# A change to a kernel

A Trainium2 kernel in raw Bass. Each change is traced through the code before it is run; then its result is given, and at the end why.

## The inputs

The reference program's inputs, by name, type and shape:

~~~text
L0_attn_x: float32 [4, 1024, 256]
L0_attn_miu_x: float32 [1, 1, 256]
L0_attn_lam: float32 [5, 1, 1, 256]
L0_attn_A: float32 [256, 160]
L0_attn_Bp: float32 [5, 32, 256]
L0_attn_td_miu: float32 [1, 1, 256]
L0_attn_tdA: float32 [256, 64]
L0_attn_tdB: float32 [64, 256]
L0_attn_u: float32 [4, 64]
L0_attn_Wk: float32 [256, 256]
L0_attn_Wv: float32 [256, 256]
L0_attn_Wr: float32 [256, 256]
L0_attn_Wo: float32 [256, 256]
L0_attn_Wg1: float32 [256, 160]
L0_attn_Wg2: float32 [160, 256]
L0_attn_gamma: float32 [256]
L0_attn_beta: float32 [256]
L0_ffn_Wr: float32 [256, 8]
L0_ffn_br: float32 [8]
L0_ffn_W1: float32 [8, 256, 512]
L0_ffn_b1: float32 [8, 512]
L0_ffn_W2: float32 [8, 512, 256]
L0_ffn_b2: float32 [8, 256]
~~~

## The kernel

This version passes the check below. Parts that the changes do not touch are left out, as marked.

~~~python
from contextlib import ExitStack
import numpy as np
import concourse.bass as bass
from concourse import mybir
F32 = mybir.dt.float32
F32R = mybir.dt.float32r
I32 = mybir.dt.int32
U32 = mybir.dt.uint32
ALU = mybir.AluOpType
ACT = mybir.ActivationFunctionType
AX = mybir.AxisListType
P = 128
NB, T, C = 4, 1024, 256
TOK = NB * T
CC = C // P
HEAD = 64
H2 = P // HEAD
# ... lines 18 to 21 left out
LORA, NS = 32, 5
GR = NS * LORA
TDR = 64
# ... lines 25 to 27 left out
LEAF = 64
LEVELS = [0, 1, 2, 4, 8, 16, 32]
UB = NB // 2
UN = UB * P
# ... lines 32 to 46 left out
ROW = IOTA + P
NROUTE = ROW + NT
# ... lines 49 to 55 stand in the diff
NJ = 2 * NB
NSEG, PITCH, SEG = NB * NS, (NB * (T + 1)) // (NB * NS), 28
SHIFT = [4 + (P * c - 4) % NS for c in range(NCH)]
BASE = [(P * c + NS - f) // NS for c, f in enumerate(SHIFT)]
GSEG = NS * SEG
TC5 = NS * GSEG
GAP = 172
PAD, TAIL = 4, 184
ROWS = NB * (T + 1) + PAD
CSN, CRN = 64, 32
def seq(u, c):
    return 2 * c + u
# ... lines 68 to 71 left out
def program(nc, io):
    with ExitStack() as ctx:
# ... lines 74 to 89 left out
        msk = sb("msk", [P, len(LEVELS), LEAF], U32)
        brr = sb("brr", [P, E])
        S = sb("S", [P, 2, UB * CC, P])
# ... lines 93 to 105 left out
        RK = sb("RK", [P, 4 * COLS])
        R, K = (RK[:, 2 * COLS * k:2 * COLS * (k + 1)].rearrange("p (u c b n) -> p u c b n", u=2, c=CC, b=UB) for k in range(2))
        D = sb("D", [P, 2, 2 * CC * UN])
# ... lines 109 to 112 left out
        AT = sb("AT", [P, 2, H2, CC, UB, P])
        AP_ = sb("AP_", [P, H2, CC, UB, LEAF])
        Ru = sb("Ru", [P, CC, UB, P // LEAF, WIDE])
# ... lines 116 to 120 left out
        rows = sb("rows", [P, 4, C])
        xs, ys = rows[:, 0:2, :], rows[:, 2:4, :]
# ... lines 123 to 133 left out
        LL = ctx.enter_context(nc.psum_tensor("LL", [P, 1024], F32))
        L = [LL[:, 0:512], LL[:, 512:1024]]
        pairs = LL[:, :].rearrange("p (g n) -> p g n", n=LSTEP)
# ... lines 137 to 139 left out
        s = {n: ctx.enter_context(nc.semaphore("s_" + n)) for n in (
            "cv cn c1 c2 w x0 x1 x2 x3 x4 x5 x6 x7 xk ck0 ck1 ck2 z_pool omx bn ag ve rs nm xna xnd tr tc sc lg xx hm h hi lo "
            "four hg hf hc cx ls lgc lgt bst cst wvc ew1 ew2 "
# ... lines 143 to 149 stand in the diff
        def cvec(col, cc):
            return vec[:, col + cc:col + cc + 1]
        def flat(a):
            return a.rearrange("p b n -> p (b n)")
        def flat4(a):
            return a.rearrange("p c b n -> p (c b n)")
        def heads(a):
            return a.rearrange("p (g i) -> p g i", i=HEAD)
        def bcast(a, n):
            return a.rearrange("p (g o) -> p g o", o=1).broadcast_to([a.shape[0], a.shape[1], n])
# ... lines 160 to 165 stand in the diff
        xall = w1[:, 0:NT * C].rearrange("p (n c) -> p n c", n=NT)
        at_row = w2[:, 0:NT * P].rearrange("p (t n) -> p t n", n=P)
# ... lines 168 to 170 left out
        FAT = 2 * CC * NSEG * SEG
# ... lines 172 to 176 left out
        wA4 = D[:, :, :].rearrange("p u n -> p (u n)")[:, 0:CC * GR * 4].rearrange("p (a m) -> p a m", m=P)
# ... lines 178 to 194 left out
        def tokens_of(c, cc, shift):
            at = PAD + cc * ROWS + BASE[c] + shift - 1
            return xnf[:, at:at + NB * (T + 1)].rearrange("p (s n) -> p s n", n=PITCH)[:, :, 0:SEG]
# ... lines 198 to 201 left out
        def first_strips():
            found = []
            for b in range(UB):
                at = [GSEG * (UB * s + b) + SHIFT[0] - (b - s) % NS for s in range(NS)]
                s = 0
                while s < NS:
                    n = 1
                    while s + n < NS and at[s + n] - at[s + n - 1] == (at[s + 1] - at[s]):
                        n += 1
                    found.append((b, at[s], at[s + 1] - at[s] if n > 1 else P, s, n))
                    s += n
            return found
        def first_codes_of(at, step, n):
            return RK[:, at:at + step * n].rearrange("p (s n) -> p s n", n=step)[:, :, 0:P]
# ... lines 216 to 218 left out
        def own_columns(c):
            at = FAT + TC5 * (c % 2) + SHIFT[c]
            return w1[:, at:at + NS * (GSEG - 1)].rearrange("p (i n) -> p i n", i=NS)[:, :, 0:P]
# ... lines 222 to 234 left out
        def totals(u, B):
            at = 0 if B == 1 else sum(COLS // b for b in (1, 2, 4, 8, 16, 32, 64) if b < B)
            return D[:, u, at:at + COLS // B]
# ... lines 238 to 242 left out
        def tensor_program(pe):
# ... lines 244 to 254 left out
            def ln_logits(j):
# ... lines 256 to 258 left out
                for cc in range(CC):
                    for t in range(4):
                        i1 = pe.matmul(LL[LORA * t:LORA * (t + 1), j * P:(j + 1) * P], wrt[:, cc, :], xrow(j, 1)[:, cc, t * P:(t + 1) * P],
                                       start=(cc == 0), stop=(cc == 1), tile_position=(0, LORA * t))
# ... lines 263 to 280 left out
            def codes(c):
# ... lines 282 to 288 left out
                for g in range(NS):
                    for cc in range(CC):
                        for t in range(NB):
                            i1 = pe.matmul(home(c)[LORA * t:LORA * (t + 1), g * GAP:g * GAP + GSEG], wA[:, cc, LORA * g:LORA * (g + 1)],
                                           xxb[c % 2][:, cc, t * GSEG:(t + 1) * GSEG], start=(cc == 0), stop=(cc == 1), tile_position=(0, LORA * t))
# ... lines 294 to 307 left out
            def mixed(u, c, n):
                q = seq(u, c)
                if n == 0:
                    if u:
                        pe.wait_ge(s["cr1"], CRN * (c + 1))
                    elif c:
                        pe.wait_ge(s["cr0"], CRN * c)
                    else:
                        pe.wait_ge(s["cx"], len(first_strips()))
                    if q:
                        pe.wait_ge(s["r"], q)
                    else:
                        pe.wait_ge(s["bst"], 2)
                        pe.wait_ge(s["tc"], NJ)
                elif n == 1:
                    if q:
                        pe.wait_ge(s["tg"], q)
                elif n == 2:
                    pe.wait_ge(s["m"], nth(u, c, 1))
                elif n == 3:
                    pe.wait_ge(s["d"], q + 1)
                else:
                    pe.wait_ge(s["m"], nth(u, c, 3))
                bk = bank(u, c, f"m{n}")
                for cc in range(CC):
                    i1 = pe.matmul(bk[:, cc * UN:(cc + 1) * UN], bst[:, n, cc * P:(cc + 1) * P], cd[:, u, n, :].bitcast(F32R), start=True, stop=True)
                i1.then_inc(s["mm"])
            def decay_down(u, c):
# ... lines 336 to 339 left out
                for cc in range(CC):
                    for b in range(UB):
                        i1 = pe.matmul(bk[TDR * b:TDR * (b + 1), 0:P], tdA[:, cc, :], mixed_in(u, c, 0, cc)[:, b * P:(b + 1) * P],
                                       start=(cc == 0), stop=(cc == 1), tile_position=(0, TDR * b))
                i1.then_inc(s["tA"])
            def decay_up(u, c):
# ... lines 346 to 348 left out
                for cc in range(CC):
                    for h in range(H2):
                        for b in range(UB):
                            rows, at = slice(TDR * b, TDR * (b + 1)), slice(HEAD * h, HEAD * (h + 1))
                            i1 = pe.matmul(both(u, c)[at, b, cc * P:(cc + 1) * P], tdB[rows, cc * P + HEAD * h:cc * P + HEAD * (h + 1)], tw[rows, :],
                                           start=True, stop=True, tile_position=(TDR * b, HEAD * h))
# ... lines 355 to 379 left out
            def gate_down(u, c):
                q = seq(u, c)
                pe.wait_ge(s["x"], nth(u, c, 4))
                pe.wait_ge(s["m"], nth(u, c, 4))
                bk = bank(u, c, "tg")
                for k in range(2):
                    for cc in range(CC):
                        i1 = pe.matmul(bk[:, k * UN:(k + 1) * UN], wg1[:, cc, k * P:(k + 1) * P], mixed_in(u, c, 4, cc), start=(cc == 0), stop=(cc == 1))
                i1.then_inc(s["gm"])
            def first_levels(u, c):
                q = seq(u, c)
                pe.wait_ge(s["k"], q + 1)
# ... lines 392 to 397 stand in the diff
                            at = slice(LEAF * k, LEAF * (k + 1))
                            for h in range(H2):
                                rows = slice(HEAD * h, HEAD * (h + 1))
# ... lines 401 to 432 stand in the diff
                if q:
# ... lines 434 to 436 left out
                for b in range(UB):
                    for cc in range(CC):
                        i1 = pe.transpose(BB[:, b * C + cc * P:b * C + (cc + 1) * P], K[:, u, cc, b, :], ident)
                i1.then_inc(s["kT"])
            def read_out(u, c, b):
                q = seq(u, c)
                if b == 0:
                    if c == NCH - 1:
                        pe.wait_ge(s["gr"], NGROW * (q + 1))
                    pe.wait_ge(s["spread"], q + 1)
                    pe.wait_ge(s["v"], q + 1)
                    if q > 1:
                        pe.wait_ge(s["S_new"], q - 1)
                    if q:
                        pe.wait_ge(s["zc"], q)
                    else:
                        pe.wait_ge(s["z_pool"], 4)
                for cc in range(CC):
                    at = b * C + cc * P
                    pe.matmul(Y[:, at:at + P], R[:, u, cc, b, :], S[:, u, b * CC + cc, :], start=True, stop=False)
                    for h in range(H2):
                        i1 = pe.matmul(Y[:, at + HEAD * h:at + HEAD * (h + 1)], AT[:, u, h, cc, b, :],
                                       V[:, u, b, cc * P + h * HEAD:cc * P + (h + 1) * HEAD], start=False, stop=(h == H2 - 1))
                if b == UB - 1:
                    i1.then_inc(s["y"])
            def state(u, c):
                pe.wait_ge(s["kt"], seq(u, c) + 1)
                for b in range(UB):
                    for cc in range(CC):
                        for h in range(H2):
                            g = b * CC + cc
                            i1 = pe.matmul(BB[HEAD * h:HEAD * (h + 1), g * HEAD:(g + 1) * HEAD],
                                           Kt[:, b, cc * P + HEAD * h:cc * P + HEAD * (h + 1)], V[:, u, b, cc * P + h * HEAD:cc * P + (h + 1) * HEAD],
                                           start=True, stop=True, tile_position=(0, HEAD * h))
                i1.then_inc(s["sm"])
            def gate_up(u, c):
                q = seq(u, c)
                pe.wait_ge(s["tx"], q + 1)
                if not q:
                    pe.wait_ge(s["gx"], 2)
                if c < NCH - 1:
                    pe.wait_ge(s["S_new"], q + 1)
                else:
                    pe.wait_ge(s["o"], q)
                for b in range(UB):
                    pe.matmul(BB[:, b * C:(b + 1) * C], tg[:, u, b * P:(b + 1) * P], wg2[:, :], start=(b == 0), stop=False)
                for b in range(UB):
                    i1 = pe.matmul(BB[:, b * C:(b + 1) * C], tgx[:, u, b * P:(b + 1) * P], wg2x[:, :], start=False, stop=(b == UB - 1))
                i1.then_inc(s["gg"])
            def gated_back(u, c):
                pe.wait_ge(s["z"], seq(u, c) + 1)
                for b in range(UB):
                    for cc in range(CC):
                        i1 = pe.transpose(Y[:, b * C + cc * P:b * C + (cc + 1) * P], z[:, b, cc * P:(cc + 1) * P], ident)
                i1.then_inc(s["zt"])
            def output(u, c):
                pe.wait_ge(s["zc"], seq(u, c) + 1)
                for b in range(UB):
                    for cc in range(CC):
                        i1 = pe.matmul(BB[:, b * C:(b + 1) * C], zT[:, b, cc * P:(cc + 1) * P], wo[:, cc, :], start=(cc == 0), stop=(cc == 1))
                i1.then_inc(s["om"])
# ... lines 498 to 525 left out
            def half(h):
# ... lines 527 to 539 left out
                read_out(u, c, 0)
                read_out(u, c, 1)
# ... lines 542 to 544 left out
                    down(fa)
# ... lines 546 to 572 stand in the diff
            for j in range(NJ):
# ... lines 574 to 595 left out
            gate_down(0, 0)
            pe.wait_ge(s["ls"], 1)
            pe.wait_ge(s["step"], 6)
            first_levels(0, 0)
# ... lines 600 to 620 stand in the diff
            key_back(0, 0)
# ... lines 622 to 625 left out
            read_out(0, 0, 0)
            read_out(0, 0, 1)
            decay_up(0, 1)
# ... lines 629 to 652 stand in the diff
            c = NCH - 1
            first_levels(1, c)
# ... lines 655 to 682 stand in the diff
        def vector_program(dve):
            def moments(j):
                st, mv, rs, nm = moments_of(j)
# ... lines 686 to 696 left out
                dve.tensor_scalar(rs, mv[:, :, 1], EPS_LN, None, ALU.add).then_inc(s["ve"])
            def normalise(j):
                st, mv, rs, nm = moments_of(j)
                dve.wait_ge(s["rs"], j + 1)
                dve.scalar_tensor_tensor(nm, mv[:, :, 0], -1.0, rs, ALU.mult, ALU.mult).then_inc(s["nm"])
                for t in (2, 3):
                    i1 = dve.tensor_scalar(xtok[:, 4 * j + t, :], xall[:, 4 * j + t, :], mv[:, t, 0:1], rs[:, t:t + 1], ALU.subtract, ALU.mult)
                i1.then_inc(s["xnd"])
            def shifted(c):
                for cc in range(CC):
                    dve.wait_ge(s["sc"], CC * (c + 1) + cc + 1)
                    i1 = dve.scalar_tensor_tensor(codes_in(c, cc), tokens_of(c, cc, 0), cvec(MX, cc), codes_in(c, cc), ALU.mult, ALU.add)
                i1.then_inc(s["xx"])
# ... lines 710 to 716 left out
            def first_low():
                for k, (b, at, step, s0, n) in enumerate(first_strips()):
                    dve.wait_ge(s["hc"], k + 1)
                    rows = first_rows(b, s0, n)
                    dve.scalar_tensor_tensor(rows.bitcast(F32R), rows, con[:, LOW:LOW + 1], first_codes_of(at, step, n), ALU.mult, ALU.add).then_inc(s["cx"])
# ... lines 722 to 731 left out
            def weights():
# ... lines 733 to 735 left out
                at = slice(2 * LORA, 4 * LORA)
                dve.tensor_tensor(bst[at, :, :], braw[at, :, :], bst[at, :, :].bitcast(F32), ALU.subtract).then_inc(s["bst"])
            def centred():
                mwv = small[:, 48:56]
                wv3 = wv[:, :, :].rearrange("p c (h i) -> p (c h) i", i=HEAD)
# ... lines 741 to 743 left out
                dve.tensor_scalar(mwv, mwv, 1.0 / HEAD, None, ALU.mult).then_inc(s["cst"])
# ... lines 745 to 747 left out
                at = slice(2 * LORA, 4 * LORA)
                dve.tensor_tensor(wg2x[at, :], raw[at, :], wg2x[at, :].bitcast(F32), ALU.subtract).then_inc(s["gx"])
                dve.wait_ge(s["cst"], 2)
                dve.tensor_tensor(wv3, wv3, bcast(mwv, HEAD), ALU.subtract).then_inc(s["wvc"])
# ... lines 752 to 841 left out
            def mixed(u, c, n):
                q = seq(u, c)
                dve.wait_ge(s["mm"], nth(u, c, n))
                dve.wait_ge(s["ba"], q + 1)
                if n == 0:
                    if q:
                        dve.wait_ge(s["rm"], q)
                elif n == 1:
                    if q:
                        dve.wait_ge(s["gm"], q)
                elif n == 2:
                    if q:
                        dve.wait_ge(s["vm"], q)
                elif n == 3:
                    dve.wait_ge(s["tA"], q + 1)
                else:
                    dve.wait_ge(s["km"], q + 1)
                bk = bank(u, c, f"m{n}")
                for cc in range(CC):
                    i1 = dve.scalar_tensor_tensor(
                        mixed_in(u, c, n, cc), bk[:, cc * UN:(cc + 1) * UN], cvec(LAM + CC * n, cc),
                        ba[:, cc, :, :].rearrange("p b n -> p (b n)"), ALU.add, ALU.mult)
                i1.then_inc(s["m"])
            def added(u, c, n):
                dve.wait_ge(s["m"], nth(u, c, n))
                buf = mixture(u, c, n)
                dve.tensor_tensor(buf, buf, xunit(u, c, 1), ALU.add).then_inc(s["x"])
            def key(u, c):
# ... lines 870 to 873 left out
                    dve.wait_ge(s["kT"], q - 1)
# ... lines 875 to 881 stand in the diff
                    dve.wait_ge(s["spread"], q)
                to = AP_[:, :, :, :, :].rearrange("p h c b n -> p (h c b) n")
                if li == 0:
                    m = msk[:, 0:1, :].broadcast_to([P, GROUPS * UB, LEAF])
                    dve.copy_predicated(to, m, pairs[:, :, 0:LEAF]).then_inc(s["a"])
# ... lines 887 to 904 stand in the diff
                tt = totals(u, B).rearrange("p (n h) -> p n h", h=2)
                r2 = flat4(R[:, u]).rearrange("p (n h t) -> p n h t", h=2, t=B)[:, :, 1, :]
                k2 = flat4(K[:, u]).rearrange("p (n h t) -> p n h t", h=2, t=B)[:, :, 0, :]
                dve.tensor_tensor(r2, r2, bcast(tt[:, :, 0], B), ALU.mult)
                dve.tensor_tensor(k2, k2, bcast(tt[:, :, 1], B), ALU.mult)
                dve.tensor_tensor(totals(u, 2 * B), tt[:, :, 0], tt[:, :, 1], ALU.mult).then_inc(s["gr"])
# ... lines 911 to 918 stand in the diff
                dve.wait_ge(s["gr"], NGROW * (q + 1))
                tot_ = D[:, u, CHUNK_TOT:CHUNK_TOT + CC * UB]
                for h in range(H2):
                    rows = slice(HEAD * h, HEAD * (h + 1))
                    Sh = S[rows, u, :, HEAD * h:HEAD * (h + 1)].rearrange("p (b c) i -> p c b i", b=UB)
                    for cc in range(CC):
                        i1 = dve.tensor_tensor(Sh[:, cc], Sh[:, cc], bcast(tot_[rows, cc * UB:(cc + 1) * UB], HEAD), ALU.mult)
                i1.then_inc(s["S_dec"])
            def add_state(u, c):
# ... lines 928 to 930 left out
                for h in range(H2):
                    rows = slice(HEAD * h, HEAD * (h + 1))
                    Sh = S[rows, u, :, HEAD * h:HEAD * (h + 1)]
                    i1 = dve.tensor_tensor(Sh, Sh, heads(BB[rows, 0:UB * CC * HEAD]), ALU.add)
                i1.then_inc(s["S_new"])
            def variance(u, c):
# ... lines 937 to 940 left out
                dve.tensor_scalar(gv, gv, 1.0 / HEAD, EPS_GN, ALU.mult, ALU.add).then_inc(s["gv"])
            def normed(u, c):
# ... lines 943 to 946 left out
                dve.tensor_tensor(heads(flat(yn)), heads(Y[:, :]), bcast(gy, HEAD), ALU.mult).then_inc(s["yg"])
            def affine(u, c):
                q = seq(u, c)
                dve.wait_ge(s["yg"], q + 1)
                dve.tensor_tensor(yn[:, :, :], yn[:, :, :], gab[:, 0:1, :].broadcast_to([P, UB, C]), ALU.mult).then_inc(s["ym"])
                dve.wait_ge(s["ym"], q + 1)
                dve.tensor_tensor(yn[:, :, :], yn[:, :, :], gab[:, 1:2, :].broadcast_to([P, UB, C]), ALU.add).then_inc(s["yb"])
# ... lines 954 to 968 left out
            def half(h):
# ... lines 970 to 973 left out
                added(u, c + 1, 0)
                gate_terms(*v)
                mixed(u, c + 1, 1)
                added(u, c + 1, 1)
                mixed(u, c + 1, 2)
# ... lines 979 to 1004 stand in the diff
            dve.wait_ge(s["cv"], 16)
# ... lines 1006 to 1018 left out
            added(0, 0, 0)
            mixed(0, 0, 1)
            added(0, 0, 1)
# ... lines 1022 to 1025 left out
            shifted(1)
            added(0, 0, 2)
# ... lines 1028 to 1031 left out
            added(0, 0, 3)
            mixed(0, 0, 4)
            low_codes(1)
            added(0, 0, 4)
            shifted(2)
            totals_of_tiles()
            mixed(1, 0, 0)
# ... lines 1039 to 1065 stand in the diff
            gate_terms(1, 0)
            mixed(0, 1, 1)
            slots()
            low_codes(4)
            shifted(5)
            added(0, 1, 1)
            mixed(0, 1, 2)
            places_of_tiles()
            low_codes(5)
            shifted(6)
# ... lines 1076 to 1124 stand in the diff
            affine(1, c)
            gated(1, c)
            expert_out(LAST[3])
        def scalar_program(act):
            def normalise(j):
                st, mv, rs, nm = moments_of(j)
                act.wait_ge(s["nm"], j + 1)
                for t in range(2):
                    i1 = act.activation(xtok[:, 4 * j + t, :], xall[:, 4 * j + t, :], ACT.Identity, bias=nm[:, t:t + 1], scale=rs[:, t:t + 1])
                i1.then_inc(s["xna"])
            def columns(j):
                act.wait_ge(s["tr"], j + 1)
                for cc in range(CC):
                    i1 = act.activation(xrow(j, 1)[:, cc, :], pair_of(j)[cc][:, :], ACT.Copy)
                i1.then_inc(s["tc"])
            def scaled(c):
# ... lines 1141 to 1144 left out
                for cc in range(CC):
                    act.activation(codes_in(c, cc), tokens_of(c, cc, 1), ACT.Copy, scale=omx[:, cc:cc + 1]).then_inc(s["sc"])
            def scaled_half(u):
# ... lines 1148 to 1150 left out
                for cc in range(CC):
                    act.activation(half_of(codes_in(0, cc), u), half_of(tokens_of(0, cc, 1), u), ACT.Copy, scale=omx[:, cc:cc + 1]).then_inc(s["sc"])
            def four_copies():
                act.wait_ge(s["c1"], 48)
                act.activation(wA4.rearrange("p a (o n) -> p a o n", n=LORA),
                               wA.rearrange("p c (g o n) -> p (c g) o n", g=NS, o=1).broadcast_to([P, CC * NS, 4, LORA]), ACT.Copy).then_inc(s["four"])
            def first_codes():
# ... lines 1158 to 1162 left out
                for b, at, step, s0, n in first_strips():
                    act.activation(first_rows(b, s0, n).bitcast(F32R), first_codes_of(at, step, n), ACT.Copy).then_inc(s["hc"])
            def codes(c):
# ... lines 1166 to 1173 left out
                act.activation(codes_hl[c % 3][:, 0, :, :].bitcast(F32R), own_columns(c), ACT.Copy).then_inc(s["hi"])
            def logits_kept():
                act.wait_ge(s["lg"], NJ)
                act.activation(lgT, LL[:, :], ACT.Copy).then_inc(s["lgc"])
            def counted():
                act.wait_ge(s["cnt"], 1)
                for n in range(2):
                    i1 = act.activation(flat(res[:, 1, :, :])[:, 256 * n:256 * (n + 1)], L[1][:, 256 * n:256 * (n + 1)], ACT.Copy)
# ... lines 1182 to 1191 left out
                act.activation(tw[:, :], bank(u, c, "tw")[:, 0:P], ACT.Tanh).then_inc(s["tw"])
            def decay(u, c):
# ... lines 1194 to 1200 stand in the diff
                i1.then_inc(s["d"])
            def value(u, c):
# ... lines 1203 to 1206 left out
                act.activation(flat(V[:, u, :, :]), bank(u, c, "v")[:, :], ACT.Copy).then_inc(s["v"])
            def receptance(u, c):
# ... lines 1209 to 1212 left out
                act.activation(flat4(R[:, u]), bank(u, c, "r")[:, :], ACT.Copy).then_inc(s["r"])
            def gate_down(u, c):
                q = seq(u, c)
                act.wait_ge(s["gm"], q + 1)
                if q > 1:
                    act.wait_ge(s["gg"], q - 1)
                act.activation(tg[:, u, :], bank(u, c, "tg")[:, :], ACT.Tanh).then_inc(s["tg"])
                act.wait_ge(s["tg"], q + 1)
                if q:
                    act.wait_ge(s["tx"], q)
                act.activation(tgh.bitcast(F32R), tg[:, u, UN:2 * UN], ACT.Copy).then_inc(s["th"])
            def bonus(u, c):
# ... lines 1225 to 1238 stand in the diff
            def spread(u, c):
                act.wait_ge(s["a"], NLEV * (seq(u, c) + 1))
                for k in range(P // LEAF):
                    at = slice(LEAF * k, LEAF * (k + 1))
                    i1 = act.activation(AT[at, u, :, :, :, at].rearrange("p h c b n -> p (h c b) n"),
                                        AP_[at, :, :, :, :].rearrange("p h c b n -> p (h c b) n"), ACT.Copy)
                i1.then_inc(s["spread"])
            def key_back(u, c):
# ... lines 1247 to 1250 left out
                act.activation(flat(Kt), BB[:, :], ACT.Copy).then_inc(s["kt"])
            def squares(u, c):
                q = seq(u, c)
                act.wait_ge(s["y"], q + 1)
                if q:
                    act.wait_ge(s["om"], q)
                act.activation(flat(sq), Y[:, :], ACT.Square).then_inc(s["sq"])
            def gated_back(u, c):
                act.wait_ge(s["zt"], seq(u, c) + 1)
                act.activation(flat(zT), Y[:, :], ACT.Copy).then_inc(s["zc"])
            def out(u, c):
                q = seq(u, c)
                act.wait_ge(s["om"], q + 1)
                if c:
                    act.wait_ge(s[f"st{u}"], 16 * c)
                act.activation(flat(res[:, u, :, :]), BB[:, :], ACT.Copy).then_inc(s["o"])
            def last_bias(f):
# ... lines 1268 to 1270 left out
                act.activation(b2t[:, f % 2, :], b2t[:, f % 2, :], ACT.Copy, scale=of_row[:, f, 1:2]).then_inc(s["bp"])
            number = {}
            def tokens(f):
# ... lines 1274 to 1276 left out
                act.activation(xsT[:, :, :].rearrange("p c n -> p (c n)"), FA[:, 0:C], ACT.Copy).then_inc(s["fx"])
                number[f] = act.value_load(expert[0:1, f:f + 1], min_val=0, max_val=E - 1)
            def weights(f):
# ... lines 1280 to 1285 left out
                act.activation(w1s[:, :, :, :].rearrange("p c k n -> p (c k n)"), w1[:, bass.ds(n * (CC * HID), CC * HID)], ACT.Copy).then_inc(s["fw"])
# ... lines 1287 to 1293 left out
            def half(h):
# ... lines 1295 to 1303 left out
                decay_down(u, c + 1)
                if fa is not None:
# ... lines 1306 to 1316 stand in the diff
                    weights(fb + 1)
                receptance(u, c + 1)
# ... lines 1319 to 1333 stand in the diff
            for dst, src in ((wrt, io["Wr"].rearrange("(c p) n -> p c n", p=P)),
                             (wA, io["A"].rearrange("(c p) n -> p c n", p=P)), (brr[:, :], io["br"].partition_broadcast(P))):
                act.dma_start(dst, src).then_inc(s["c1"], 16)
            act.wait_ge(s["z_pool"], 1)
# ... lines 1338 to 1358 left out
            value(0, 0)
            counted()
# ... lines 1361 to 1379 stand in the diff
            decay_down(0, 1)
            codes(5)
            scaled(6)
# ... lines 1383 to 1422 stand in the diff
        def gpsimd_program(pool):
            def inverse_deviation(j):
                rs = moments_of(j)[2]
                pool.wait_ge(s["ve"], j + 1)
                pool.tensor_tensor(rs, rs, mhalf[:, 0:1].broadcast_to([P, 4]), ALU.pow).then_inc(s["rs"])
# ... lines 1428 to 1486 left out
            pool.memset(xnT[:, :, :, 0:1], 0.0).then_inc(s["z_pool"])
            pool.memset(hsT[:, :, :], 0.0).then_inc(s["z_pool"])
            pool.wait_ge(s["z_pool"], 2)
            pool.memset(S[:, :, :, :], 0.0)
            pool.memset(AP_[:, :, :, :, :], 0.0).then_inc(s["z_pool"])
            pool.memset(aT, 0.0).then_inc(s["z_pool"])
            for j in range(NJ):
                inverse_deviation(j)
            pool.memset(aT1, 0.0).then_inc(s["z_pool"])
# ... lines 1496 to 1516 left out
        def sync_program(sp):
# ... lines 1518 to 1532 left out
            def out_is_x(k):
                if k < NCH:
                    at = slice(NB * P * k, NB * P * (k + 1))
                    sp.dma_start(io["out"][at, :], io["x"][at, :]).then_inc(s["out"], 16)
# ... lines 1537 to 1566 left out
            sp.wait_ge(s["z_pool"], 2)
# ... lines 1568 to 1615 left out
def constants():
# ... lines 1617 to 1631 left out
    for n, B in enumerate(LEVELS):
        at = (s == t) if B == 0 else (s // (2 * B) == t // (2 * B)) & (s % (2 * B) < B) & (t % (2 * B) >= B)
# ... lines 1634 to 1659 left out
~~~

## The check

Each version is built for the chip and then run in the instruction-level simulator with its race detector on. The run must end, and the outputs must be finite and agree with the reference within bounds. A version can fail by a data race, a semaphore race, a deadlock, NaN or inf, wrong values, a read of memory that it has not written, or a refusal by the build. The simulator fills memory that was never written with NaN and refuses most reads of bytes that still belong to an earlier tile.

## Change 1, to the kernel above

~~~diff
--- before.py
+++ after.py
@@ -49,7 +49,9 @@
 COLS = CC * UN
 CHUNK_TOT = sum(COLS // B for B in (1, 2, 4, 8, 16, 32, 64))
 NLEV = len(LEVELS)
-NPAIR = NLEV
+NVISIT = 3
+NSAVE = 4
+SAVED = (2, 4, 16, 32)
 WIDE = LEAF + LEAF // 2
 LSTEP = 512 // (CC * UB)
 NGROW = 7
@@ -143,7 +145,7 @@
             "step exp cnt slot att ohp inv back srow drow ex "
             "cr0 cr1 "
             "ba mm m x tA tw tB d km k vm v rm r gm tg th tx gx "
-            "ru lev a gr big spread "
+            "ru lev a gr sv big spread "
             "kT kt y sq S_dec sm S_new gg va gv gy yg ym yb z zt zc om o st0 st1 "
             "xs0 xs1 b20 b21 bp fxt fx fw fhm fh fym fy ys0 ys1 "
             "out").split()}
@@ -160,6 +162,8 @@
         xnT = xnf[:, PAD:PAD + CC * ROWS].rearrange("p (c n) -> p c n", c=CC)[:, :, 0:NB * (T + 1)].rearrange("p c (b t) -> p c b t", b=NB)
         ident = con[:, IDN:IDN + P]
         tgh = con[:, TRI:TRI + UN]
+        rsv = Ru[:, :, :, :, :].rearrange("p c b k n -> p (c b k n)")[:, 0:COLS].rearrange("p (x g n) -> p x g n", x=2, n=LEAF // 2)
+        ksv = [[D[:, u, 0:COLS].rearrange("p (g n) -> p g n", n=LEAF), AT[:, 1 - u].rearrange("p h c b n -> p (h c b) n")[:, :, LEAF:P]] for u in range(2)]
         aT = AT[:, 0].rearrange("p h c b n -> p (h c b n)")
         aT1 = AT[:, 1].rearrange("p h c b n -> p (h c b n)")
         rout = flat(rows)[:, 0:NROUTE]
@@ -392,6 +396,7 @@
                 pe.wait_ge(s["ru"], q + 1)
                 if q:
                     pe.wait_ge(s["big"], q)
+                    pe.wait_ge(s["a"], NLEV * q)
                 for cc in range(CC):
                     for b in range(UB):
                         for k in range(P // LEAF):
@@ -401,32 +406,42 @@
                                 i1 = pe.matmul(pairs[at, (h * CC + cc) * UB + b, 0:WIDE], K[rows, u, cc, b, at], Ru[rows, cc, b, k, :],
                                                start=True, stop=True, tile_position=(HEAD * h, LEAF * k))
                 i1.then_inc(s["lev"])
-            def level(u, c, li):
-                q = seq(u, c)
-                pe.wait_ge(s["a"], NLEV * q + li)
-                pe.wait_ge(s["gr"], NGROW * q + li - 1)
-                B = LEVELS[li]
+            def level(li, at_col, ks, rs):
                 for cc in range(CC):
                     for b in range(UB):
                         for k in range(P // LEAF):
-                            at = slice(LEAF * k, LEAF * (k + 1))
                             for h in range(H2):
                                 rows = slice(HEAD * h, HEAD * (h + 1))
-                                now = R[rows, u, cc, b, at].rearrange("p (n h t) -> p n h t", h=2, t=B)[:, :, 1, :]
-                                i1 = pe.matmul(pairs[at, (h * CC + cc) * UB + b, 0:LEAF // 2], K[rows, u, cc, b, at], now,
-                                               start=True, stop=True, tile_position=(HEAD * h, LEAF * k))
-                i1.then_inc(s["lev"])
-            def block(u, c):
-                q = seq(u, c)
+                                i1 = pe.matmul(pairs[LEAF * k:LEAF * (k + 1), (h * CC + cc) * UB + b, at_col:at_col + LEAF // 2], ks(rows, cc, b, k),
+                                               rs(rows, cc, b, k), start=True, stop=True, tile_position=(HEAD * h, LEAF * k))
+                return i1
+            def saved_level(u, li, at_col):
+                n = SAVED.index(LEVELS[li]) % 2
+                return level(li, at_col, lambda rows, cc, b, k: ksv[u][n][rows, 4 * cc + 2 * b + k, :], lambda rows, cc, b, k: rsv[rows, n, 4 * cc + 2 * b + k, :])
+            def own_level(u, li, at_col):
+                return level(li, at_col, lambda rows, cc, b, k: K[rows, u, cc, b, LEAF * k:LEAF * (k + 1)],
+                             lambda rows, cc, b, k: R[rows, u, cc, b, LEAF * k:LEAF * (k + 1)].rearrange("p (n h t) -> p n h t", h=2, t=LEVELS[li])[:, :, 1, :])
+            def middle_levels(u, c):
+                q = seq(u, c)
+                pe.wait_ge(s["a"], NLEV * q + 2)
+                pe.wait_ge(s["sv"], NSAVE * q + 2)
+                pe.wait_ge(s["gr"], NGROW * q + 3)
+                saved_level(u, 2, 0)
+                saved_level(u, 3, LEAF // 2)
+                own_level(u, 4, WIDE).then_inc(s["lev"])
+            def last_levels(u, c):
+                q = seq(u, c)
+                pe.wait_ge(s["a"], NLEV * q + 5)
+                pe.wait_ge(s["sv"], NSAVE * (q + 1))
                 pe.wait_ge(s["gr"], NGROW * q + 6)
-                pe.wait_ge(s["a"], NLEV * (q + 1))
                 for cc in range(CC):
                     for b in range(UB):
                         for h in range(H2):
                             rows = slice(HEAD * h, HEAD * (h + 1))
-                            i1 = pe.matmul(pairs[0:LEAF, (h * CC + cc) * UB + b, 0:LEAF], K[rows, u, cc, b, 0:LEAF],
-                                           R[rows, u, cc, b, LEAF:P], start=True, stop=True, tile_position=(HEAD * h, 0))
-                i1.then_inc(s["lev"])
+                            pe.matmul(pairs[0:LEAF, (h * CC + cc) * UB + b, 0:LEAF], K[rows, u, cc, b, 0:LEAF],
+                                      R[rows, u, cc, b, LEAF:P], start=True, stop=True, tile_position=(HEAD * h, 0))
+                saved_level(u, 5, LEAF)
+                saved_level(u, 6, WIDE).then_inc(s["lev"])
             def key_back(u, c):
                 q = seq(u, c)
                 pe.wait_ge(s["gr"], NGROW * (q + 1))
@@ -546,27 +561,23 @@
                 key(u, c + 1)
                 if fb is not None:
                     tokens(fb)
-                level(*v, 2)
                 mixed(u, c + 1, 3)
                 value(u, c + 1)
                 if fb is not None:
                     hidden(fb)
-                level(*v, 3)
                 mixed(u, c + 1, 4)
                 receptance(u, c + 1)
-                level(*v, 4)
                 if fb is not None:
                     down(fb)
+                middle_levels(*v)
                 if fc is not None:
                     tokens(fc)
-                level(*v, 5)
                 gate_up(u, c)
                 if fc is not None:
                     hidden(fc)
-                level(*v, 6)
                 gated_back(u, c)
                 gate_down(u, c + 1)
-                block(*v)
+                last_levels(*v)
                 output(u, c)
                 if fc is not None:
                     down(fc)
@@ -600,21 +611,17 @@
             codes(2)
             mixed(1, 0, 1)
             decay_down(1, 0)
-            level(0, 0, 2)
             mixed(1, 0, 2)
             decay_up(1, 0)
-            level(0, 0, 3)
             key(1, 0)
             mixed(1, 0, 3)
-            level(0, 0, 4)
+            middle_levels(0, 0)
             value(1, 0)
             mixed(1, 0, 4)
-            level(0, 0, 5)
             codes(3)
-            level(0, 0, 6)
             receptance(1, 0)
-            block(0, 0)
             gate_down(1, 0)
+            last_levels(0, 0)
             mixed(0, 1, 0)
             codes(4)
             mixed(0, 1, 1)
@@ -629,24 +636,20 @@
             first_levels(1, 0)
             key(0, 1)
             codes(6)
-            level(1, 0, 2)
             mixed(0, 1, 3)
             value(0, 1)
             codes(7)
-            level(1, 0, 3)
             mixed(0, 1, 4)
             receptance(0, 1)
+            middle_levels(1, 0)
             table(0)
             table(1)
-            level(1, 0, 4)
             table(2)
             table(3)
-            level(1, 0, 5)
             gate_up(0, 0)
-            level(1, 0, 6)
             gated_back(0, 0)
             gate_down(0, 1)
-            block(1, 0)
+            last_levels(1, 0)
             output(0, 0)
             for h in range(1, NU - 2):
                 half(h)
@@ -655,28 +658,24 @@
             tokens(LAST[0])
             hidden(LAST[0])
             read_out(0, c, 0)
-            level(1, c, 2)
             read_out(0, c, 1)
             down(LAST[0])
-            level(1, c, 3)
+            middle_levels(1, c)
             tokens(LAST[1])
             gate_up(0, c)
-            level(1, c, 4)
             hidden(LAST[1])
-            level(1, c, 5)
+            gated_back(0, c)
+            output(0, c)
+            last_levels(1, c)
             down(LAST[1])
-            gated_back(0, c)
             tokens(LAST[2])
-            level(1, c, 6)
-            output(0, c)
             hidden(LAST[2])
-            block(1, c)
+            read_out(1, c, 0)
+            read_out(1, c, 1)
             down(LAST[2])
             tokens(LAST[3])
-            read_out(1, c, 0)
-            read_out(1, c, 1)
+            gate_up(1, c)
             hidden(LAST[3])
-            gate_up(1, c)
             down(LAST[3])
             gated_back(1, c)
             output(1, c)
@@ -875,7 +874,7 @@
                 dve.scalar_tensor_tensor(flat4(K[:, u]), D[:, u, 0:COLS], 1.0, bank(u, c, "k")[:, :], ALU.min, ALU.mult).then_inc(s["k"])
             def level(u, c, li):
                 q = seq(u, c)
-                dve.wait_ge(s["lev"], NPAIR * q + max(li, 1))
+                dve.wait_ge(s["lev"], NVISIT * q + (1 if li < 2 else 2 if li < 5 else 3))
                 if li:
                     dve.wait_ge(s["a"], NLEV * q + li)
                 elif q:
@@ -887,18 +886,25 @@
                 else:
                     B = LEVELS[li]
                     n = LEAF // (2 * B)
-                    now = pairs[:, :, LEAF:WIDE] if li == 1 else pairs[:, :, 0:LEAF // 2]
+                    at = {1: LEAF, 2: 0, 3: LEAF // 2, 4: WIDE, 5: LEAF, 6: WIDE}[li]
+                    now = pairs[:, :, at:at + LEAF // 2]
                     to = to.rearrange("p g (n h t) -> p g n h t", h=2, t=B)[:, :, :, 1, :]
                     m = msk[:, li, 0:LEAF // 2].rearrange("p (o n t) -> p o n t", o=1, t=B).broadcast_to([P, GROUPS * UB, n, B])
                     dve.copy_predicated(to, m, now.rearrange("p g (n t) -> p g n t", t=B)).then_inc(s["a"])
-            def grow(u, c, B, i):
-                q = seq(u, c)
+            def grow(u, c, B):
+                q = seq(u, c)
+                i = (1, 2, 4, 8, 16, 32, 64).index(B)
                 if B == 1:
                     dve.wait_ge(s["d"], q + 1)
+                    dve.wait_ge(s["lev"], NVISIT * q + 1)
                 else:
                     dve.wait_ge(s["gr"], NGROW * q + i)
+                if B in SAVED:
+                    dve.wait_ge(s["sv"], NSAVE * q + SAVED.index(B) + 1)
+                if B == 8:
+                    dve.wait_ge(s["lev"], NVISIT * q + 2)
                 if B == LEAF:
-                    dve.wait_ge(s["lev"], NPAIR * (q + 1))
+                    dve.wait_ge(s["lev"], NVISIT * (q + 1))
                 if B == 64 and q > 1:
                     dve.wait_ge(s["S_dec"], q - 1)
                 n = COLS // (2 * B)
@@ -911,8 +917,6 @@
             def levels(u, c, *of):
                 for li in of:
                     level(u, c, li)
-                    if li:
-                        grow(u, c, LEVELS[li], li - 1)
             def decay_state(u, c):
                 q = seq(u, c)
                 dve.wait_ge(s["y"], q + 1)
@@ -979,26 +983,30 @@
                 added(u, c + 1, 2)
                 decay_state(u, c)
                 add_state(u, c)
+                grow(*v, 1)
                 levels(*v, 0, 1)
                 if fa is not None:
                     expert_out(fa)
+                grow(*v, 2)
                 key(u, c + 1)
-                levels(*v, 2)
                 mixed(u, c + 1, 3)
+                grow(*v, 4)
                 added(u, c + 1, 3)
                 variance(u, c)
-                levels(*v, 3)
+                mixed(u, c + 1, 4)
+                added(u, c + 1, 4)
                 normed(u, c)
-                mixed(u, c + 1, 4)
-                levels(*v, 4)
                 if fb is not None:
                     expert_out(fb)
                 affine(u, c)
-                levels(*v, 5)
-                added(u, c + 1, 4)
+                grow(*v, 8)
+                levels(*v, 2, 3)
+                grow(*v, 16)
                 gated(u, c)
-                levels(*v, 6)
-                grow(*v, 64, 6)
+                levels(*v, 4)
+                grow(*v, 32)
+                grow(*v, 64)
+                levels(*v, 5, 6)
                 if fc is not None:
                     expert_out(fc)
             dve.wait_ge(s["z_pool"], 1)
@@ -1039,27 +1047,31 @@
             added(1, 0, 0)
             tiles_of_experts()
             dve.wait_ge(s["z_pool"], 3)
+            grow(0, 0, 1)
             levels(0, 0, 0, 1)
             mixed(1, 0, 1)
+            grow(0, 0, 2)
             added(1, 0, 1)
             mixed(1, 0, 2)
-            levels(0, 0, 2)
+            grow(0, 0, 4)
             added(1, 0, 2)
             low_codes(2)
-            levels(0, 0, 3)
             key(1, 0)
+            grow(0, 0, 8)
             mixed(1, 0, 3)
+            levels(0, 0, 2, 3)
+            grow(0, 0, 16)
+            shifted(3)
             levels(0, 0, 4)
-            shifted(3)
-            levels(0, 0, 5)
+            grow(0, 0, 32)
             added(1, 0, 3)
             mixed(1, 0, 4)
             gate_terms(0, 0)
             added(1, 0, 4)
-            levels(0, 0, 6)
             low_codes(3)
             shifted(4)
-            grow(0, 0, 64, 6)
+            grow(0, 0, 64)
+            levels(0, 0, 5, 6)
             places()
             mixed(0, 1, 0)
             added(0, 1, 0)
@@ -1076,49 +1088,57 @@
             added(0, 1, 2)
             decay_state(0, 0)
             add_state(0, 0)
+            grow(1, 0, 1)
             levels(1, 0, 0, 1)
             key(0, 1)
+            grow(1, 0, 2)
             low_codes(6)
             shifted(7)
-            levels(1, 0, 2)
             mixed(0, 1, 3)
+            grow(1, 0, 4)
             added(0, 1, 3)
             at_rows(0)
             at_rows(1)
             low_codes(7)
             variance(0, 0)
-            levels(1, 0, 3)
             at_rows(2)
             at_rows(3)
             normed(0, 0)
             mixed(0, 1, 4)
+            grow(1, 0, 8)
+            levels(1, 0, 2, 3)
+            affine(0, 0)
+            grow(1, 0, 16)
+            added(0, 1, 4)
             levels(1, 0, 4)
-            affine(0, 0)
-            levels(1, 0, 5)
-            added(0, 1, 4)
+            grow(1, 0, 32)
             gated(0, 0)
-            levels(1, 0, 6)
             experts_of_tiles()
             table()
             rows_of_tiles()
-            grow(1, 0, 64, 6)
+            grow(1, 0, 64)
+            levels(1, 0, 5, 6)
             for h in range(1, NU - 2):
                 half(h)
             c = NCH - 1
             gate_terms(1, c)
+            grow(1, c, 1)
             levels(1, c, 0, 1)
-            levels(1, c, 2)
+            grow(1, c, 2)
+            grow(1, c, 4)
             variance(0, c)
             expert_out(LAST[0])
-            levels(1, c, 3)
+            grow(1, c, 8)
+            levels(1, c, 2, 3)
             normed(0, c)
+            grow(1, c, 16)
+            levels(1, c, 4)
             affine(0, c)
-            levels(1, c, 4)
+            grow(1, c, 32)
             gated(0, c)
-            levels(1, c, 5)
+            grow(1, c, 64)
+            levels(1, c, 5, 6)
             expert_out(LAST[1])
-            levels(1, c, 6)
-            grow(1, c, 64, 6)
             expert_out(LAST[2])
             variance(1, c)
             normed(1, c)
@@ -1194,7 +1214,7 @@
                 q = seq(u, c)
                 act.wait_ge(s["tB"], q + 1)
                 if q > 1:
-                    act.wait_ge(s["gr"], NGROW * (q - 2) + 1)
+                    act.wait_ge(s["lev"], NVISIT * (q - 1))
                 for cc in range(CC):
                     i1 = act.activation(D[:, u, cc * UN:(cc + 1) * UN].rearrange("p (b n) -> p b n", b=UB), both(u, c)[:, :, cc * P:(cc + 1) * P],
                                         ACT.Exp, bias=cvec(TDM, cc))
@@ -1225,14 +1245,26 @@
                 q = seq(u, c)
                 act.wait_ge(s["r"], q + 1)
                 if q:
-                    act.wait_ge(s["lev"], NPAIR * (q - 1) + 1)
+                    act.wait_ge(s["lev"], NVISIT * q)
                 for cc in range(CC):
                     act.activation(Ru[:, cc, :, :, 0:LEAF], R[:, u, cc, :, :].rearrange("p b (k n) -> p b k n", n=LEAF), ACT.Copy, scale=cvec(UU, cc))
                 act.activation(Ru[:, :, :, :, LEAF:WIDE].rearrange("p c b k n -> p (c b k) n"),
                                flat4(R[:, u]).rearrange("p (g n o) -> p g n o", n=LEAF // 2, o=2)[:, :, :, 1], ACT.Copy).then_inc(s["ru"])
+            def saved(u, c, B):
+                q, n = seq(u, c), SAVED.index(B)
+                act.wait_ge(s["gr"], NGROW * q + (1, 2, 4, 8, 16, 32).index(B))
+                if n % 2:
+                    if q:
+                        act.wait_ge(s["y"], q)
+                    else:
+                        act.wait_ge(s["z_pool"], 5)
+                act.activation(ksv[u][n % 2].rearrange("p g (n h t) -> p g n h t", h=2, t=B)[:, :, :, 0, :],
+                               flat4(K[:, u]).rearrange("p (g n h t) -> p g n h t", n=LEAF // (2 * B), h=2, t=B)[:, :, :, 0, :], ACT.Copy)
+                act.activation(rsv[:, n % 2, :, :].rearrange("p g (n t) -> p g n t", t=B),
+                               flat4(R[:, u]).rearrange("p (g n h t) -> p g n h t", n=LEAF // (2 * B), h=2, t=B)[:, :, :, 1, :], ACT.Copy).then_inc(s["sv"])
             def block(u, c):
                 q = seq(u, c)
-                act.wait_ge(s["lev"], NPAIR * (q + 1))
+                act.wait_ge(s["lev"], NVISIT * (q + 1))
                 if q > 1:
                     act.wait_ge(s["y"], q - 1)
                 act.activation(AT[0:LEAF, u, :, :, :, LEAF:P].rearrange("p h c b n -> p (h c b) n"), pairs[0:LEAF, :, 0:LEAF], ACT.Copy).then_inc(s["big"])
@@ -1306,11 +1338,13 @@
                     weights(fa + 1)
                 squares(u, c)
                 decay(u, c + 1)
+                saved(*v, 2)
                 if h == 1:
                     weights(0)
                 if fb is not None:
                     tokens(fb)
                     last_bias(fb)
+                saved(*v, 4)
                 value(u, c + 1)
                 if fb is not None:
                     rectified(fb)
@@ -1319,15 +1353,17 @@
                 if fc is not None:
                     tokens(fc)
                     last_bias(fc)
-                bonus(u, c + 1)
+                saved(*v, 16)
                 if fc is not None:
                     rectified(fc)
+                saved(*v, 32)
                 gated_back(u, c)
                 gate_down(u, c + 1)
                 if fc is not None:
                     weights(fc + 1)
                 block(*v)
                 spread(*v)
+                bonus(u, c + 1)
                 out(u, c)
             act.dma_start(vec[:, :], io["vec"]).then_inc(s["cv"], 16)
             act.dma_start(con[:, :], io["con"]).then_inc(s["cn"], 16)
@@ -1361,19 +1397,23 @@
             receptance(0, 0)
             bonus(0, 0)
             gate_down(0, 0)
+            saved(0, 0, 2)
             codes(2)
             decay_down(1, 0)
+            saved(0, 0, 4)
             scaled(3)
             decay(1, 0)
             value(1, 0)
+            saved(0, 0, 16)
             codes(3)
+            saved(0, 0, 32)
             scaled(4)
             receptance(1, 0)
+            gate_down(1, 0)
             act.wait_ge(s["z_pool"], 4)
             block(0, 0)
+            spread(0, 0)
             bonus(1, 0)
-            gate_down(1, 0)
-            spread(0, 0)
             codes(4)
             scaled(5)
             key_back(0, 0)
@@ -1383,40 +1423,47 @@
             squares(0, 0)
             decay(0, 1)
             codes(6)
+            saved(1, 0, 2)
             scaled(7)
             value(0, 1)
+            saved(1, 0, 4)
             codes(7)
             receptance(0, 1)
-            bonus(0, 1)
+            saved(1, 0, 16)
+            saved(1, 0, 32)
             gated_back(0, 0)
             gate_down(0, 1)
-            act.wait_ge(s["z_pool"], 5)
             block(1, 0)
             spread(1, 0)
+            bonus(0, 1)
             out(0, 0)
             for h in range(1, NU - 2):
                 half(h)
             c = NCH - 1
             tokens(LAST[0])
             last_bias(LAST[0])
+            saved(1, c, 2)
             rectified(LAST[0])
             weights(LAST[1])
+            saved(1, c, 4)
             squares(0, c)
             tokens(LAST[1])
             last_bias(LAST[1])
+            saved(1, c, 16)
             rectified(LAST[1])
+            saved(1, c, 32)
+            gated_back(0, c)
             weights(LAST[2])
-            gated_back(0, c)
+            out(0, c)
+            block(1, c)
+            spread(1, c)
             tokens(LAST[2])
             last_bias(LAST[2])
-            out(0, c)
             rectified(LAST[2])
             weights(LAST[3])
-            block(1, c)
-            spread(1, c)
+            squares(1, c)
             tokens(LAST[3])
             last_bias(LAST[3])
-            squares(1, c)
             rectified(LAST[3])
             gated_back(1, c)
             out(1, c)
~~~

### Trace

1. The hunks in order.
 - Constants: `NPAIR` becomes `NVISIT = 3`, plus `NSAVE = 4` and `SAVED = (2, 4, 16, 32)`.
 - Semaphores: `sv` is added.
 - Views: `rsv` lies over `Ru`; `ksv[u]` lies over `D[:, u, 0:COLS]` and over columns 64:128 of `AT[:, 1 - u]`.
 - PE: `first_levels` also waits on `a`. Six later visits become `middle_levels` and `last_levels`, and the call order changes.
 - DVE: `level` reads new columns. `grow` is separated from `levels` and gains waits on `lev` and `sv`.
 - ACT: `decay` and `bonus` wait on other `lev` counts, `saved` is new, and `bonus`, `gate_down`, `spread` and the tail move.

2. Shapes. `COLS` = 2·256 = 512. `Ru` has 2·2·2·96 = 768 elements per partition, and `rsv` takes 512 = 2·8·32. `ksv[u][0]` is 8·64 = 512 and its index `4 * cc + 2 * b + k` matches the (c b k) order. `ksv[u][1]` has H2·CC·UB = 8 groups of 64. No SBUF is added. ACT writes only SBUF here, and the matmul operands stay F32 in SBUF.

3. PSUM columns. `LSTEP` = 512 // 4 = 128. First visit: 0:96. Middle: level 2 at 0:32, level 3 at 32:64, level 4 at 96:128. Last: block at 0:64, level 5 at 64:96, level 6 at 96:128. The DVE map `{1: LEAF, 2: 0, 3: LEAF // 2, 4: WIDE, 5: LEAF, 6: WIDE}` is the same. Groups 0-3 (h = 0) are in bank 0 and 4-7 (h = 1) in bank 1, so the two row tiles never write one bank. Every matmul is a single start/stop, so a cleared written bit harms no accumulation.

4. Is the right stage of K and R used? `saved` waits `gr` ≥ 7q+1, 2, 4, 5 for B = 2, 4, 16, 32, which are the grows below B. `grow(B)` for these B waits `sv` ≥ 4q+1, 2, 3, 4, so the copy precedes the change. Level 4 (B = 8) reads K and R live after `gr` ≥ 7q+3, and `grow(8)` waits `lev` ≥ 3q+2. The block waits `gr` ≥ 7q+6, and `grow(64)` waits `lev` ≥ 3(q+1). All stages match the old sequence.

5. Are half-written save slots read? Only the h = 0 columns of K are copied, yet the matmul loads all 64. The other columns hold old decays or older data in D, or zeros or older data in AT; `saved(0, 0, 4)` waits `z_pool` ≥ 5, the `aT1` memset (increments: xnT 1, hsT 2, AP_ 3, aT 4, aT1 5). Those output rows have s % 2B ≥ B, where the mask from `constants` is false. The memory is written and the rows are discarded.

6. Slot reuse. `saved(16)` overwrites slot 0, which `saved_level(u, 2, 0)` read. It waits `gr` ≥ 7q+4, signalled by `grow(8)`, itself behind `lev` ≥ 3q+2. Closed, and slot 1 at B = 32 likewise.

7. `rsv` over `Ru`: `grow(1)` waits `lev` ≥ 3q+1, so the first matmuls have read `Ru` before `saved(2)`. The next `bonus` waits `lev` ≥ 3q of its own q, so all three earlier visits are over. D: `grow(1)` is the last printed reader of columns 0:512, since B = 2 totals start at 512 and `CHUNK_TOT` is 1016. The next `decay` for that u waits `lev` ≥ 3(q-1), which is the end of visit set q-2. Closed.

8. Does `ksv[u][1]` destroy a live AT? `AT[:, 1 - u]` belongs to unit q-1, and `saved` waits `y` ≥ q, its read-out. At q = 1, AT[0] is overwritten after `y` ≥ 1. Later `block` rewrites rows 0:64, columns 64:128, and `spread` rows 64:128, columns 64:128. Rows 64:128, columns 0:64 must remain zero and are outside the view. `block` of q+1 waits `lev` ≥ 3(q+2), beyond the reads. Closed.

9. PE against readers of LL. `first_levels` waits `big` ≥ q and `a` ≥ 7q; middle waits `a` ≥ 7q+2; last waits `a` ≥ 7q+5. Thus no PE write meets a DVE or ACT read, disjoint columns included.

10. ACT against DVE. `block` waits `lev` ≥ 3(q+1) and reads `pairs[0:LEAF, :, 0:LEAF]`. DVE `level` 5 and 6 wait for the same count and read 64:128 of the same banks. Previously the block matmul waited `a` ≥ 7(q+1), so those reads were separated. Now nothing orders them; `grow(64)` between them on DVE is time, not an order. The Trainium skill's PSUM page says two engines reading one bank × quadrant together collide on silicon. The columns are disjoint and both are reads, so it is no ordinary data race. Whether the check's detector counts two reads is not shown. This remains open as a risk.

11. Deadlock at the start, q = 0. DVE `grow(1)` needs `lev` 1, and `bonus(0, 0)` precedes it. ACT `saved(2)` gives `sv` 1 and lets `grow(2)` go; `saved(4)` gives 2 and lets `grow(4)` go. PE `middle_levels(0, 0)` needs `a` 2, `sv` 2, `gr` 3, all available, and PE `mixed(1, 0, 3)` before it needs `decay(1, 0)`, ahead on ACT. DVE `grow(8)` goes. `saved(16)` follows `value(1, 0)`, whose PE part follows middle. `shifted(3)` then feeds PE `codes(3)`, ACT `codes(3)` and `saved(32)`, while `grow(32)` comes later on DVE. `gate_down(1, 0)` on PE precedes last, and DVE has issued `added(1, 0, 4)` before `grow(64)`. No cycle.

12. Middle trip, `half`. With q the q of `v`: ACT `decay(u, c + 1)` waits for a `lev` from the preceding half. `saved(*v, 4)` needs `y` ≥ q, already required by `squares`. PE middle comes after `down(fb)`; DVE reaches `grow(*v, 4)` before `expert_out(fb)`. `saved(*v, 16)` follows `tokens(fc)`, which PE issues after middle. `gate_up` needs `S_new`, earlier on DVE. `last_levels` needs level 4 and `grow(32)`, both before DVE stops at `grow(64)`. It advances.

13. Start of unit (1, 0): `saved(1, 0, 4)` is after `value(0, 1)`; PE reaches that through `codes(6)` and `mixed(0, 1, 3)`, needing nothing after `grow(1, 0, 4)`. `codes(7)` needs `shifted(7)`, earlier on DVE. PE middle needs `gr` 10 and `receptance` only. `sv` reaches 8 before last.

14. Tail. `saved(1, c, 4)` waits for `read_out(0, c, 1)`, which PE issues before middle. `gated(0, c)` on DVE follows `grow(32)` and needs `gate_up`, ahead of `gated_back`. ACT `out(0, c)` follows PE `output(0, c)`, before last. `gate_up(1, c)` waits `o` ≥ q, supplied. `squares(1, c)` and `tokens(LAST[3])` match the PE order of read-out, then tokens. Waits inside left-out expert helpers are not visible; the order among expert steps is unchanged.

15. Semaphores: `sv` has one producer (ACT) and waiters at exact counts; `lev` rises three per unit, and all printed uses were converted. AP_ reuse keeps its `spread` wait.

16. Weighing. The boldest new access, K saved over the other unit's AT, is closed by `act.wait_ge(s["y"], q)` and `z_pool` 5. Values and progress hold. The one open place is the simultaneous ACT and DVE read of LL after `lev` ≥ 3(q+1), a fault only if two reads are counted as a bank conflict. The forecast is a pass, with that risk as the alternative.

Verdict before the run: it passes the check (chance of passing: 73 in 100).

### Result

The version failed with a data race.

~~~text
PsumBankConflict: PSUM bank conflict (core 0): DVE READ(LL) and the earlier Activation READ(LL) both use PSUM bank 6, partitions 0-31, and nothing orders them: the earlier instruction is Activation instruction #98 and engine DVE is only synchronized with Activation instructions through #94.
Prior Instruction I-8679 : ACT Activation wait:S[s_lev]>=3 out=[dt.float32@AT_set+64:[[2048, 64], [128, 8], [1, 64]]] in=[dt.float32@LL_set:[[1024, 64], [128, 8], [1, 64]], 0, 1, 0] func=ActivationFunctionType.Copy  update:S[s_big]++1
Current Instruction I-6494 : DVE CopyPredicated wait:S[s_a]>=5 out=[dt.float32@AP__set+16:[[512, 128], [32, 16], [1, 16]]] in=[dt.uint32@msk_set+320:[[448, 128], [0, 8], [1, 32]], dt.float32@LL_set+64:[[1024, 128], [128, 8], [1, 32]]]  update:S[s_a]++1
~~~

## Trying a fix

Step 10: Activation I-8679 is `block`, after `lev` >= 3; DVE I-6494 is level 5, after `a` >= 5, reading bank 6, partitions 0-31. `block` must wait for all seven levels. Immediately following `spread` already waits for that count, so this place adds no dependency cycle.

~~~diff
--- before.py
+++ after.py
@@ -1266,4 +1266,5 @@
                 q = seq(u, c)
                 act.wait_ge(s["lev"], NVISIT * (q + 1))
+                act.wait_ge(s["a"], NLEV * (q + 1))
                 if q > 1:
                     act.wait_ge(s["y"], q - 1)
~~~

Levels 5 and 6 finish before `block` reads LL, and `first_levels` of the next unit waits for `big`, so its writes and the next DVE reads follow. Every printed `block` call is followed directly by `spread`, which needs the same `a` count, so no deadlock is added. Nothing is allocated. The remaining risk is a second fault hidden behind this early stop, for instance in the left-out waits around the moved calls. Chance of passing: 85 in 100.

The patched version passed the check.

The run bears out step 10's finding that nothing ordered the two reads: `block` now follows levels 5 and 6, so the patch cures the fault; it was not run on a chip. The overlap that it takes away, between the `block` copy and those two DVE reads, is the one that the bank rule forbids, since the copy and each DVE read touch both banks of LL on partitions 0-63. "must wait for all seven levels" is too strong: a wait for `big` ≥ q+1 in DVE `level` at `li` = 5 would order the pair the other way.

## Why change 1 failed

The deciding rule is in the Trainium skill's PSUM page: a ScalarE read and a VectorE read on one bank × quadrant raise `PSUM_COLLISION`, disjoint columns included, and mostly return wrong data. On silicon that harm comes when the two reads overlap in time.

Before the change, the PE block visit waited `pe.wait_ge(s["a"], NLEV * (q + 1))`, so the DVE level reads were over before ACT was released. Whether `grow(64)` would keep the reads apart in time was not run.

The trace in hindsight. Step 10 found the exact pair and why the old kernel was safe. It then left the case open with "Whether the check's detector counts two reads is not shown", and step 16 forecast a pass on that doubt.

Step 10 named the page's rule, whose wording is "reads against reads included", but softened the measured result to a mere risk. The list of failures under "The check" does not name bank conflicts, so only the message shows that the check counts two reads. Step 16 was wrong to call the pair a fault only if the check counts it: the shared count 3(q+1), with no wait between the two readers, was enough before the run to call the pair unordered and unsafe on silicon.

Step 9 holds for PE writes against readers, but it did not compare the two readers with each other.

Step 7 calls `grow(1)` the last printed reader of D columns 0:512. That is false: PE later reads `ksv[u][0]` there, at B = 2 and B = 16. Its closure still stands, because `decay` waits `lev` ≥ 3(q-1), after those visits.

Two smaller statements are also inexact. Step 1 says that `decay` waits on another `lev` count, but before the change it waited on `gr`. Step 13 says that the middle visit of unit (1, 0) needs `gr` 10 and `receptance` only, but it also waits `a` ≥ 9 and `sv` ≥ 6. Both are supplied without that visit: levels 0 and 1 stand before `grow(1, 0, 2)` on DVE, and `grow(1, 0, 4)`, which gives `gr` 10, itself waits `sv` ≥ 6.

To carry over. When several PSUM visits are merged under one semaphore count, list every engine released by that count and order any ACT and DVE accesses to the same bank and quadrant, even two reads of disjoint columns.
